# A change to a kernel

A Trainium2 kernel in raw Bass. Each change is traced through the code before it is run; then its result is given, and at the end why.

## The inputs

The reference program's inputs, by name, type and shape:

~~~text
x: float32 [32, 256, 320]
ctx_2048: float32 [32, 120, 512]
fside_S_0: float32 [256]
L0_xattn_W_q: float32 [320, 320]
L0_xattn_W_k: float32 [512, 320]
L0_xattn_W_v: float32 [512, 320]
L0_xattn_W_k_ip: float32 [512, 320]
L0_xattn_W_v_ip: float32 [512, 320]
L0_xattn_W_out: float32 [320, 320]
L0_xattn_b_out: float32 [320]
~~~

## The kernel

This version passes the check below. Parts that the changes do not touch are left out, as marked.

~~~python
import concourse.bass as bass
from concourse import mybir
from contextlib import ExitStack
B, S, C = 32, 256, 320
T_ALL, E = 120, 512
N_IP = 4
T = T_ALL - N_IP
H = 20
DH = C // H
SCALE = DH ** -0.5
SEM_SCALE = 0.5
EPS = 1e-12
P = 128
QB = S // P
KC, KE = 3, E // P
ROWS = [P, P, C - 2 * P]
PAIRS = H // 2
QUAD = 2 * DH
HU = 4
UNITS = H // HU * QB
ALL = B * UNITS
ZW = N_IP + 2 + DH
BLK = ZW + T + ZW
YW = ZW + T
CP = KC * P
KQ = 3
VG = 2
POWS = 5
BACK = 5
def cross_attention(nc, x, xt01, xt2, ctxt, ipt, mask, wq, wk, wv, wki, wvi, wo, bo,
                    ident_c, headmask_c, ipmask_c, out):
    f32, f32r = mybir.dt.float32, mybir.dt.float32r
    ALU = mybir.AluOpType
    ACT = mybir.ActivationFunctionType
    AX = mybir.AxisListType.X
    ctx = ExitStack()
    with ctx:
        def sb(name, shape, dt=f32):
            return ctx.enter_context(nc.sbuf_tensor(name, shape, dt))
        def ps(name, shape):
            return ctx.enter_context(nc.psum_tensor(name, shape, f32))
        def sem(name):
            return ctx.enter_context(nc.semaphore(name))
# ... lines 44 to 50 left out
        ipmask = sb("ipmask", [H * N_IP, C])
        smask = sb("smask", [P, QB])
        expo = sb("expo", [P, 1])
        scale_c = sb("scale_c", [P, 1])
        ipinv = sb("ipinv", [P, B * N_IP])
        kipT = sb("kipT", [P, KC, B * N_IP])
        kiphi = sb("kiphi", [P, KC, B * N_IP], f32r)
# ... lines 58 to 62 left out
        cT = [sb(f"cT{i}", [P, KE, T_ALL]) for i in range(2)]
        xn_both = sb("xn_both", [P, 2, QB, C])
        xn = [xn_both[:, i] for i in range(2)]
        viprep = [sb(f"viprep{i}", [H * N_IP, C]) for i in range(2)]
        xhi, xlo = sb("xhi", [P, KC, S], f32r), sb("xlo", [P, KC, S], f32r)
        chi, clo = sb("chi", [P, KE, T_ALL], f32r), sb("clo", [P, KE, T_ALL], f32r)
        qhi, qlo = sb("qhi", [P, KC, S], f32r), sb("qlo", [P, KC, S], f32r)
        khi, klo = sb("khi", [P, KC, T], f32r), sb("klo", [P, KC, T], f32r)
        kdhi, kdlo = sb("kdhi", [P, KC, 2, T_ALL], f32r), sb("kdlo", [P, KC, 2, T_ALL], f32r)
        qs = [sb(f"qs{i}", [P, PAIRS, S], f32r) for i in range(2)]
        ks = [sb(f"ks{i}", [P, PAIRS, 2 * T_ALL], f32r) for i in range(2)]
        rhs = [sb(f"rhs{i}", [T, H // 2, BLK]) for i in range(2)]
        vbd = [sb(f"vbd{i}", [H * N_IP, C]) for i in range(2)]
        rowmax = sb("rowmax", [P, 2, HU])
        shifted = sb("shifted", [P, 4, HU, T_ALL])
        prob = sb("prob", [P, 4, HU, T])
        probT = sb("probT", [T, 2, HU, P])
        yp = sb("yp", [P, 2, HU, T])
        norm2 = [sb(f"norm2{i}", [P, QB * H]) for i in range(2)]
        zlo = [sb(f"zlo{i}", [P, QB * H, ZW]) for i in range(2)]
        sip = [sb(f"sip{i}", [P, QB * H, N_IP]) for i in range(2)]
# ... lines 84 to 95 left out
        y = [y_both[:, i] for i in range(2)]
        def early(buffer, k, n):
            flat = buffer[:].rearrange("p a b -> p (a b)" if len(buffer.shape) == 3 else
                                       "p a b c -> p (a b c)")
            return flat[:, 0:k * n].rearrange("p (k n) -> p k n", k=k)
        Wk, Wv = early(prob, KE, CP), early(shifted, KE, C)
        ipT, ipT2 = early(zlo[0], KE, B * N_IP), early(zlo[1], KE, B * N_IP)
        Wki, Wvi, Wo = early(on_both, KE, C), early(y_both, KE, C), early(xn_both, KC, C)
        scoresP = [ps(f"scoresP{i}", [P, 512]) for i in range(2)]
        transP = ps("transP", [P, 512])
        sharedP = ps("sharedP", [P, 512])
        yP = [ps(f"yP{i}", [P, 2, 512]) for i in range(2)]
        vip_dram = nc.dram_tensor("vip_scratch", (B, N_IP, C), f32, kind="Internal").ap()
# ... lines 109 to 112 left out
        qs_in = [sem(f"qs_in{i}") for i in range(2)]
# ... lines 114 to 118 left out
        kip_split, kdip_ready = sem("kip_split"), sem("kdip_ready")
        ip_floor, ip_inv, kip_ready, vip_ready = (sem("ip_floor"), sem("ip_inv"), sem("kip_ready"),
                                                  sem("vip_ready"))
        scores_mm, max_done, shift_done, exp_done = (sem("scores_mm"), sem("max_done"),
                                                     sem("shift_done"), sem("exp_done"))
        trans_mm, probT_ready, y_mm, yp_done, zlo_done = (sem("trans_mm"), sem("probT_ready"),
                                                          sem("y_mm"), sem("yp_done"), sem("zlo_done"))
        sip_done = sem("sip_done")
        kq_mm, kq_free = sem("kq_mm"), sem("kq_free")
        vg_mm, vg_free = sem("vg_mm"), sem("vg_free")
        back_mm, back_free = sem("back_mm"), sem("back_free")
        g_copied, hi_done, kd_ready, vbd_ready = (sem("g_copied"), sem("hi_done"), sem("kd_ready"),
                                                  sem("vbd_ready"))
        split_hi, split_done, oT_done = sem("split_hi"), sem("split_done"), sem("oT_done")
        floor_done, rl_done, norm2c_done, rnorm_done, on_done = (
            sem("floor_done"), sem("rl_done"), sem("norm2c_done"),
            sem("rnorm_done"), sem("on_done"))
        cos_done, fused_done, fmax_done, fsh_done, fexp_done = (
            sem("cos_done"), sem("fused_done"), sem("fmax_done"), sem("fsh_done"), sem("fexp_done"))
# ... lines 138 to 140 left out
        N_WEIGHTS = 16 * 11
        N_CONSTS = 16 * 4
        def wait(eng, s, n):
            if not isinstance(n, int) or n > 0:
                eng.wait_ge(s, n)
        def is_unit(b, u):
            return not isinstance(b, int) or 0 <= UNITS * b + u < ALL
        def is_batch(b):
            return not isinstance(b, int) or 0 <= b < B
        def every_batch(eng, batch):
            for b in (-2, -1, 0, 1):
                batch(b, b % 2, b // 2)
            with eng.Fori(1, B // 2 - 2) as i:
                for par in range(2):
                    batch(i * 2 + par, par, i)
            for b in range(B - 4, B + 2):
                batch(b, b % 2, b // 2)
        def parts_in(s, pair):
            return s, 256 * (pair + 1)
        def slot(u):
            u %= UNITS
            return slice(u % QB * H + u // QB * HU, u % QB * H + u // QB * HU + HU)
        @block.sync
        def _(sp):
# ... lines 165 to 179 left out
            def load_batch(b, par):
                sp.dma_start(xT[par][:, 0:2, :], xt01[b]).then_inc(batch_in[par], 16)
                for half in range(2):
                    sp.dma_start(xT[par][ROWS[2] * half:ROWS[2] * (half + 1), 2, :], xt2[b]).then_inc(
                        batch_in[par], 16)
                sp.dma_start(cT[par][:], ctxt[b]).then_inc(batch_in[par], 16)
            def copy_parts(stack, hi, lo, parts, s):
                for r in range(P // QUAD):
                    n = len(range(r, PAIRS, P // QUAD))
                    for i, part in enumerate(parts):
                        src = (hi, lo)[part][QUAD * r:QUAD * (r + 1), 0:n]
                        if len(src.shape) == 4:
                            src = src.rearrange("p m e t -> p m (e t)")
                        sp.dma_start(stack[QUAD * i:QUAD * (i + 1), r:PAIRS:P // QUAD, :].bitcast(f32),
                                     src.bitcast(f32)).then_inc(s, 16)
            load_batch(0, 0)
            def batch(b, par, pair):
                if is_batch(b + 3):
                    wait(sp, split_done, 2 * (b + 2))
                    load_batch(b + 3, 1 - par)
                if isinstance(b, int) and b == -1:
                    sp.wait_ge(vip_ready, 1)
                    sp.dma_start(vip_dram.rearrange("b n c -> (b n) c"), vip[:]).then_inc(vip_out, 16)
                    sp.wait_ge(vip_out, 16)
                if is_batch(b):
                    wait(sp, vbd_ready, b - 1)
                    sp.dma_start(viprep[par][:], vip_dram[b].unsqueeze(0).broadcast_to(
                        [H, N_IP, C])).then_inc(vip_in[par], 16)
                    wait(sp, back_free, BACK * (b - 1))
                    sp.dma_start(xn[par][:], x[b].rearrange("(q p) c -> p q c", p=P)).then_inc(
                        xn_in[par], 16)
                if is_batch(b - 2):
                    wait(sp, back_free, BACK * (b - 1))
                    sp.dma_start(out[b - 2].rearrange("(q p) c -> p q c", p=P), y[par][:]).then_inc(
                        stored[par], 16)
                if is_batch(b + 2):
                    sp.wait_ge(kd_ready, b + 3)
                    copy_parts(ks[par], kdhi, kdlo, (0, 1, 0, 1), ks_in[par])
                    sp.wait_ge(kq_free, KQ * (b + 3))
                    copy_parts(qs[par], qhi, qlo, (0, 0, 1, 1), qs_in[par])
            every_batch(sp, batch)
            for par in range(2):
                sp.wait_ge(stored[par], 16 * (B // 2))
        @block.tensor
        def _(pe):
            mm, tr = nc.tensor.matmul, nc.tensor.transpose
            pe.wait_ge(preset, 1)
            pe.wait_ge(ip_squared, 1)
            for k in range(KE):
                last = mm(transP[:, 0:B * N_IP], ones[:], ipT2[:, k, :], start=k == 0, stop=k == KE - 1)
# ... lines 230 to 244 left out
            def products_of(dst, operands):
                for n, (stationary, moving) in enumerate(operands):
                    last = mm(dst, stationary, moving, start=n == 0, stop=n == len(operands) - 1)
                return last
            def kq(b, par, pair, piece):
                if not is_batch(b):
                    return
                if piece == 0:
                    wait(pe, back_free, BACK * (b - 3))
                    if isinstance(b, int) and 0 < b < 4:
                        pe.wait_ge(vg_free, VG * b)
                wait(pe, kq_free, KQ * b + piece)
                pe.wait_ge(split_done, 2 * b + (1 if piece == 0 else 2))
                if piece == 0:
                    for m in range(KC):
                        last = products_of(sharedP[:, m * T:(m + 1) * T], [
                            (w[:, k, m * P:(m + 1) * P], c[:, k, 0:T]) for k in range(KE)
                            for w, c in ((Wkhi, chi), (Wklo, chi), (Wkhi, clo))])
                else:
                    for m in (0, 1) if piece == 1 else (2,):
# ... lines 265 to 270 left out
            def vg(b, par, pair, piece):
                if not is_batch(b):
                    return
                if piece == 0:
                    pe.wait_ge(kq_free, KQ * (b + 1))
                wait(pe, vg_free, VG * b + piece)
                if piece == 0:
                    last = products_of(sharedP[0:T, 0:C], [
                        (c[:, k, 0:T], w[:, k, :]) for k in range(KE)
                        for c, w in ((chi, Wvhi), (chi, Wvlo), (clo, Wvhi))])
                else:
                    last = products_of(sharedP[0:T, 0:T_ALL], [
                        (c[:, k, 0:T], d[:, k, :]) for k in range(KE)
                        for c, d in ((chi, chi), (chi, clo), (clo, chi))])
                last.then_inc(vg_mm, 1)
            def back(b, par, pair, piece):
                if not is_batch(b):
                    return
                if piece == 0:
                    n = VG * (b + 4)
                    pe.wait_ge(vg_free, min(n, VG * B) if isinstance(n, int) else n)
                if piece == 0:
                    pe.wait_ge(pip_done, b + 1)
# ... lines 294 to 318 left out
            def scores(b, par, pair, u):
# ... lines 320 to 322 left out
                if u == 0:
                    pe.wait_ge(*parts_in(qs_in[par], pair))
                    pe.wait_ge(*parts_in(ks_in[par], pair))
                wait(pe, shift_done, UNITS * b + u - 1)
                for j in range(2):
                    last = mm(scoresP[u % 2][:, 2 * T_ALL * j:2 * T_ALL * (j + 1)],
                              qs[par][:, 2 * g + j, q * P:(q + 1) * P], ks[par][:, 2 * g + j, :],
                              start=True, stop=True)
                last.then_inc(scores_mm, 1)
            def transposes(b, par, u):
                if not is_unit(b, u):
                    return
                pe.wait_ge(exp_done, UNITS * b + u + 1)
                wait(pe, probT_ready, UNITS * b + u)
                for h in range(HU):
                    last = tr(transP[0:T, h * P:(h + 1) * P], prob[:, (2 * par + u) % 4, h, :], ident[:])
                last.then_inc(trans_mm, 1)
# ... lines 340 to 352 left out
            SHARED = [(vg, 1, 0), (vg, 1, 1), (back, -2, 0), (back, -2, 1), (back, -2, 2),
                      (back, -2, 3), (back, -2, 4), (kq, 2, 0), (kq, 2, 1), (kq, 2, 2)]
            def batch(b, par, pair):
                for u in range(UNITS):
                    what, off, piece = SHARED[u]
                    what(b + off, (par + off) % 2, pair + (par + off) // 2, piece)
                    if u + 2 < UNITS:
                        scores(b, par, pair, u + 2)
                    else:
                        scores(b + 1, 1 - par, pair + par, u + 2 - UNITS)
                    transposes(b, par, u)
                    if u:
                        products(b, par, u - 1)
                    else:
                        products(b - 1, 1 - par, UNITS - 1)
            every_batch(pe, batch)
        @block.scalar
        def _(act):
# ... lines 371 to 378 left out
            copy(kipT[0:ROWS[2], 2, :], sharedP[0:ROWS[2], 2 * P:3 * P]).then_inc(kip_ready, 1)
            act.wait_ge(ip_v_mm, 1)
            copy(vip[:], scoresP[0][:, 0:C]).then_inc(vip_ready, 1)
            def kq(b, par, pair, piece):
                if not is_batch(b):
                    return
                act.wait_ge(kq_mm, KQ * b + piece + 1)
                if piece == 0:
                    wait(act, kd_ready, b)
                    copy(khi[:], sharedP[:, 0:KC * T].rearrange("p (m t) -> p m t", m=KC)).then_inc(hi_done, 1)
                elif piece == 1:
                    if not isinstance(b, int) or b > 0:
                        act.wait_ge(*parts_in(qs_in[1 - par], pair - 1 + par))
                    copy(qhi[:, 0:2, :], sharedP[:, 0:2 * S].rearrange("p (m s) -> p m s", m=2)
                         ).then_inc(hi_done, 1)
                else:
                    copy(qhi[0:ROWS[2], 2, :], sharedP[0:ROWS[2], 0:S]).then_inc(hi_done, 1)
            def vg(b, par, pair, piece):
                if not is_batch(b):
                    return
                act.wait_ge(vg_mm, VG * b + piece + 1)
                if piece == 0:
                    wait(act, y_mm, UNITS * (b - 1))
                    for r in range(2):
                        at = r * YW + ZW - DH
                        last = copy(rhs[par][:, :, at:at + DH],
                                    sharedP[0:T, 0:C].rearrange("p (j r d) -> p r j d", r=2, d=DH)[:, r])
                    last.then_inc(vg_free, 1)
                else:
                    copy(rhs[par][:, :, ZW:YW], sharedP[0:T, 0:T].unsqueeze(1).broadcast_to(
                        [T, H // 2, T])).then_inc(g_copied, 1)
            def back(b, par, pair, piece):
                if not is_batch(b):
                    return
                if piece < 3:
                    act.wait_ge(back_mm, BACK * b + piece + 1)
                if piece == 0:
                    copy(pipT[:], sharedP[0:H * N_IP, 0:S]).then_inc(back_free, 1)
                elif piece == 1:
                    copy(oThi[:, 0:2, :], sharedP[:, 0:2 * S].rearrange("p (m s) -> p m s", m=2)
                         ).then_inc(oT_done, 1)
                elif piece == 2:
                    copy(oThi[0:ROWS[2], 2, :], sharedP[0:ROWS[2], 0:S]).then_inc(oT_done, 1)
            def split(b, par, pair, piece):
                if not is_batch(b):
                    return
                if piece == 0:
                    act.wait_ge(batch_in[par], 64 * (pair + 1))
                    wait(act, vg_mm, VG * b)
                    copy(chi[:], cT[par][:]).then_inc(split_hi, 1)
                else:
                    wait(act, kq_mm, KQ * b)
                    copy(xhi[:], xT[par][:]).then_inc(split_hi, 1)
            def evac_trans(b, par, u):
                if not is_unit(b, u):
                    return
                act.wait_ge(trans_mm, UNITS * b + u + 1)
                wait(act, y_mm, UNITS * b + u - 1)
                copy(probT[:, u % 2, :, :], transP[0:T, :].rearrange("t (h s) -> t h s", h=HU)
                     ).then_inc(probT_ready, 1)
            def exp_unit(b, par, u):
                if not is_unit(b, u):
                    return
                act.wait_ge(shift_done, UNITS * b + u + 1)
                wait(act, yp_done, UNITS * b + u - 3)
                nc.scalar.activation(prob[:, (2 * par + u) % 4, :, :], shifted[:, (2 * par + u) % 4, :, 0:T], ACT.Exp,
                                     scale=SCALE).then_inc(exp_done, 1)
            def evac_zlo(b, par, u):
                if not is_unit(b, u):
                    return
                act.wait_ge(yp_done, UNITS * b + u + 1)
                if u == 0:
                    wait(act, cos_done, b - 1)
                    wait(act, on_done, b - 1)
                z = yP[u % 2][:, :, 0:2 * YW]
                for r in range(2):
                    at = r * (YW + T)
                    dst = zlo[par][:, slot(u), :].rearrange("p (k r) z -> p r k z", r=2)[:, r]
                    last = copy(dst, z[:, :, at:at + ZW])
                last.then_inc(zlo_done, 1)
            SHARED = [(vg, 1, 0), (vg, 1, 1), (back, -2, 0), (back, -2, 1), (back, -2, 2),
                      (back, -2, 3), (back, -2, 4), (kq, 2, 0), (kq, 2, 1), (kq, 2, 2)]
            def batch(b, par, pair):
                for u in range(UNITS):
                    what, off, piece = SHARED[u]
                    what(b + off, (par + off) % 2, pair + (par + off) // 2, piece)
                    evac_trans(b, par, u)
                    if u + 1 < UNITS:
                        exp_unit(b, par, u + 1)
                    else:
                        exp_unit(b + 1, 1 - par, 0)
                    if u >= 2:
                        evac_zlo(b, par, u - 2)
                    else:
                        evac_zlo(b - 1, 1 - par, u - 2 + UNITS)
                    if u in (3, 4):
                        split(b + 2, par, pair + 1, u - 3)
                    if u == 8 and is_batch(b - 1):
                        act.wait_ge(fsh_done, b)
                        wait(act, pip_done, b - 1)
                        nc.scalar.activation(fexp[:], fsh[:], ACT.Exp).then_inc(fexp_done, 1)
            every_batch(act, batch)
        @block.vector
        def _(dve):
            v = nc.vector
            v.memset(ones[:], 1.0)
            for t in (khi, klo, kipT):
                v.memset(t[:].bitcast(f32), 0.0)
            for i in range(2):
                v.memset(rhs[i][:], 0.0)
# ... lines 489 to 496 left out
            dve.wait_ge(weights_in, N_WEIGHTS)
            v.tensor_tensor(ipT2[:], ipT[:], ipT[:], ALU.mult).then_inc(ip_squared, 1)
            whole = [(Wk[:], Wkhi[:], Wklo[:]), (Wq[:], Wqhi[:], Wqlo[:]), (Wv[:], Wvhi[:], Wvlo[:]),
                     (Wo[:, 0:2, :], Wohi[:, 0:2, :], Wolo[:, 0:2, :]),
                     (Wo[0:ROWS[2] + 1, 2, :], Wohi[0:ROWS[2] + 1, 2, :], Wolo[0:ROWS[2] + 1, 2, :])]
            for w, hi, _ in whole:
                last = v.tensor_copy(hi, w)
            last.then_inc(w_split, 1)
            dve.wait_ge(w_split, 1)
            for w, hi, lo in whole:
                last = v.tensor_tensor(lo, w, hi.bitcast(f32), ALU.subtract)
            last.then_inc(w_split, 1)
            dve.wait_ge(w_split, 2)
            low_rows = slice(ROWS[2], P)
            v.tensor_copy(Wqhi[low_rows, 2, :], Wqlo[low_rows, 2, :].bitcast(f32)).then_inc(w_split, 1)
            dve.wait_ge(kip_ready, 1)
            v.tensor_copy(kiphi[:], kipT[:]).then_inc(kip_split, 1)
            dve.wait_ge(kip_split, 1)
            v.tensor_tensor(kiplo[:], kipT[:], kiphi[:].bitcast(f32), ALU.subtract).then_inc(kip_split, 1)
            dve.wait_ge(ip_norm_mm, 1)
            v.tensor_scalar(ipinv[:], transP[:, 0:B * N_IP], EPS * EPS, 1.0 / SEM_SCALE ** 2,
                            ALU.max, ALU.mult).then_inc(ip_floor, 1)
            dve.wait_ge(consts_in, N_CONSTS)
            def softmax_shift(b, par, u):
                if not is_unit(b, u):
                    return
                sc = scoresP[u % 2][:, 0:HU * T_ALL].rearrange("p (h t) -> p h t", h=HU)
                dve.wait_ge(scores_mm, UNITS * b + u + 1)
                v.tensor_reduce(rowmax[:, u % 2, :], sc[:, :, 0:T], AX, ALU.max).then_inc(max_done, 1)
                dve.wait_ge(max_done, UNITS * b + u + 1)
                wait(dve, exp_done, UNITS * b + u - 3)
                wait(dve, sip_done, UNITS * b + u - 3)
                v.tensor_tensor(shifted[:, (2 * par + u) % 4, :, :], sc, rowmax[:, u % 2, :].unsqueeze(2).broadcast_to(
                    [P, HU, T_ALL]), ALU.subtract).then_inc(shift_done, 1)
            def y_times_p(b, par, u):
                if not is_unit(b, u):
                    return
                dve.wait_ge(y_mm, UNITS * b + u + 1)
                if u == 0:
                    wait(dve, norm2c_done, b - 1)
                for h in range(HU):
                    at = ZW + h % 2 * T
                    i = slot(u).start + h
                    last = v.scalar_tensor_tensor(yp[:, u % 2, h, :], yP[u % 2][:, h // 2, at:at + T], 1.0,
                                                  prob[:, (2 * par + u) % 4, h, :], ALU.mult, ALU.mult,
                                                  accum_out=norm2[par][:, i:i + 1])
                last.then_inc(yp_done, 1)
            def low_part(b, par, pair, piece):
                if not is_batch(b):
                    return
                dve.wait_ge(hi_done, 3 * b + piece + 1)
                if piece == 0:
                    wait(dve, kd_ready, b)
                    last = v.tensor_tensor(klo[:], sharedP[:, 0:KC * T].rearrange("p (m t) -> p m t", m=KC),
                                           khi[:].bitcast(f32), ALU.subtract)
                elif piece == 1:
                    if not isinstance(b, int) or b > 0:
                        dve.wait_ge(*parts_in(qs_in[1 - par], pair - 1 + par))
                    last = v.tensor_tensor(qlo[:, 0:2, :], sharedP[:, 0:2 * S].rearrange("p (m s) -> p m s", m=2),
                                           qhi[:, 0:2, :].bitcast(f32), ALU.subtract)
                else:
                    last = v.tensor_tensor(qlo[0:ROWS[2], 2, :], sharedP[0:ROWS[2], 0:S],
                                           qhi[0:ROWS[2], 2, :].bitcast(f32), ALU.subtract)
                last.then_inc(kq_free, 1)
            def z_columns(b, par):
                if not is_batch(b):
                    return
                dve.wait_ge(g_copied, b + 1)
                if isinstance(b, int) and b == 0:
                    dve.wait_ge(ip_inv, 1)
                for r in range(2):
                    at = r * YW
                    last = v.tensor_tensor(
                        rhs[par][:, :, at:at + N_IP],
                        sharedP[0:T, T:T_ALL].unsqueeze(1).broadcast_to([T, H // 2, N_IP]),
                        ipinv[0:T, bass.ds(b * N_IP, N_IP)].unsqueeze(1).broadcast_to([T, H // 2, N_IP]),
                        ALU.mult)
                last.then_inc(vg_free, 1)
# ... lines 575 to 586 left out
            def per_head(t):
                return t[:].unsqueeze(2).broadcast_to([P, QB * H, N_IP])
            def ip_scores(b, par):
                if not is_batch(b):
                    return
                dve.wait_ge(rnorm_done, POWS * (b + 1))
                v.tensor_tensor(cosn[:], zlo[par][:, :, 0:N_IP], per_head(rnorm), ALU.mult).then_inc(cos_done, 1)
                dve.wait_ge(cos_done, b + 1)
                dve.wait_ge(sip_done, UNITS * (b + 1))
                v.tensor_tensor(fused[:], sip[par][:], cosn[:], ALU.add).then_inc(fused_done, 1)
                dve.wait_ge(fused_done, b + 1)
                v.tensor_reduce(fmax[:], fused[:], AX, ALU.max).then_inc(fmax_done, 1)
                dve.wait_ge(fmax_done, b + 1)
                wait(dve, fexp_done, b)
                v.tensor_tensor(fsh[:], fused[:], per_head(fmax), ALU.subtract).then_inc(fsh_done, 1)
            def ip_probs(b, par):
                if not is_batch(b):
# ... lines 604 to 616 left out
            def low_output(b, piece):
                if not is_batch(b):
                    return
                dve.wait_ge(oT_done, 2 * b + piece)
                if piece == 1:
                    v.tensor_tensor(oTlo[:, 0:2, :], sharedP[:, 0:2 * S].rearrange("p (m s) -> p m s", m=2),
                                    oThi[:, 0:2, :].bitcast(f32), ALU.subtract).then_inc(back_free, 1)
                else:
                    v.tensor_tensor(oTlo[0:ROWS[2], 2, :], sharedP[0:ROWS[2], 0:S],
                                    oThi[0:ROWS[2], 2, :].bitcast(f32), ALU.subtract).then_inc(back_free, 1)
            def output(b, par, pair, q):
                if not is_batch(b):
                    return
                dve.wait_ge(back_mm, BACK * b + 4 + q)
                if q == 0:
                    dve.wait_ge(xn_in[par], 16 * (pair + 1))
                    wait(dve, stored[par], 16 * pair)
                v.tensor_tensor(y[par][:, q, :], sharedP[:, 0:C], xn[par][:, q, :], ALU.add).then_inc(back_free, 1)
            def batch(b, par, pair):
                for u in range(UNITS):
                    if u >= 2:
                        y_times_p(b, par, u - 2)
                    else:
                        y_times_p(b - 1, 1 - par, u - 2 + UNITS)
                    if u + 1 < UNITS:
                        softmax_shift(b, par, u + 1)
                    else:
                        softmax_shift(b + 1, 1 - par, 0)
                    if u == 1:
                        z_columns(b + 1, 1 - par)
                    if u == 2:
                        norms(b - 1, 1 - par)
                    if u in (3, 4):
                        low_output(b - 2, u - 2)
                    if u in (5, 6):
                        output(b - 2, par, pair - 1, u - 5)
                    if u in (7, 8, 9):
                        low_part(b + 2, par, pair + 1, u - 7)
                    if u == 8:
                        ip_scores(b - 1, 1 - par)
                    if u == 9:
                        ip_probs(b - 1, 1 - par)
            every_batch(dve, batch)
        @block.gpsimd
        def _(pool):
            g = nc.gpsimd
            def spread(dst, k, n):
                return g.tensor_tensor(dst, k.unsqueeze(2).broadcast_to([P, KC, 2, n]),
                                       headmask[:].unsqueeze(1).unsqueeze(3).broadcast_to([P, KC, 2, n]),
                                       ALU.mult)
            g.memset(scale_c[:], SCALE)
            g.memset(expo[:], -0.5).then_inc(expo_set, 1)
            pool.wait_ge(expo_set, 1)
            pool.wait_ge(ip_floor, 1)
            g.tensor_tensor(ipinv[:], ipinv[:], expo[:].broadcast_to([P, B * N_IP]), ALU.pow).then_inc(ip_inv, 1)
            pool.wait_ge(consts_in, N_CONSTS)
            pool.wait_ge(kip_split, 2)
            spread(kdiphi[:], kiphi[:].bitcast(f32), B * N_IP)
            spread(kdiplo[:], kiplo[:].bitcast(f32), B * N_IP).then_inc(kdip_ready, 1)
            pool.wait_ge(kdip_ready, 1)
            def ip_columns(b, par, u):
                if not is_unit(b, u):
                    return
                pool.wait_ge(shift_done, UNITS * b + u + 1)
                if u == 0:
                    wait(pool, fused_done, b - 1)
                g.tensor_tensor(sip[par][:, slot(u), :], shifted[:, (2 * par + u) % 4, :, T:T_ALL],
                                scale_c[:].unsqueeze(2).broadcast_to([P, HU, N_IP]), ALU.mult).then_inc(sip_done, 1)
            def divide(b, par):
                if not is_batch(b):
                    return
                pool.wait_ge(rl_done, b + 1)
                wait(pool, back_mm, BACK * (b - 1))
                g.tensor_tensor(on[par][:].rearrange("p q (h d) -> p (q h) d", d=DH),
                                zlo[par][:, :, ZW - DH:ZW],
                                rl[:].unsqueeze(2).broadcast_to([P, QB * H, DH]), ALU.mult).then_inc(on_done, 1)
            def split(b, par, piece):
                if not is_batch(b):
                    return
                pool.wait_ge(split_hi, 2 * b + piece + 1)
                if piece == 0:
                    g.tensor_tensor(clo[:], cT[par][:], chi[:].bitcast(f32), ALU.subtract).then_inc(split_done, 1)
                else:
                    g.tensor_tensor(xlo[:], xT[par][:], xhi[:].bitcast(f32), ALU.subtract).then_inc(split_done, 1)
            def k_blocks(b, par, pair):
                if not is_batch(b):
                    return
                pool.wait_ge(kq_free, KQ * b + 1)
                if not isinstance(b, int) or b > 0:
                    pool.wait_ge(*parts_in(ks_in[1 - par], pair - 1 + par))
                spread(kdhi[:, :, :, 0:T], khi[:].bitcast(f32), T)
                spread(kdlo[:, :, :, 0:T], klo[:].bitcast(f32), T)
                cols = bass.ds(b * N_IP, N_IP)
                for m in range(KC):
                    g.tensor_copy(kdhi[:, m, :, T:T_ALL], kdiphi[:, m, :, cols].bitcast(f32))
                    last = g.tensor_copy(kdlo[:, m, :, T:T_ALL], kdiplo[:, m, :, cols].bitcast(f32))
                last.then_inc(kd_ready, 1)
            def vip_blocks(b, par, pair):
                if not is_batch(b):
                    return
                pool.wait_ge(vip_in[par], 16 * (pair + 1))
                wait(pool, back_mm, BACK * (b - 1))
                g.tensor_tensor(vbd[par][:], viprep[par][:], ipmask[:], ALU.mult).then_inc(vbd_ready, 1)
            def batch(b, par, pair):
                for u in range(UNITS):
                    if u + 1 < UNITS:
                        ip_columns(b, par, u + 1)
                    else:
                        ip_columns(b + 1, 1 - par, 0)
                    if u == 8:
                        k_blocks(b + 2, par, pair + 1)
                    if 3 <= u < 3 + POWS and is_batch(b - 1):
                        if u == 3:
                            pool.wait_ge(norm2c_done, b)
                            wait(pool, cos_done, b - 1)
                        w = QB * H // POWS
                        cols = slice(w * (u - 3), w * (u - 2))
                        g.tensor_tensor(rnorm[:, cols], norm2c[:, cols], expo[:].broadcast_to([P, w]),
                                        ALU.pow).then_inc(rnorm_done, 1)
                    if u in (4, 5):
                        split(b + 2, par, u - 4)
                    if u == 6:
                        divide(b - 1, 1 - par)
                    if u == 0:
                        vip_blocks(b - 1, 1 - par, pair - 1 + par)
            every_batch(pool, batch)
def kernel(**inputs):
# ... lines 744 to 768 left out
    for name, a in arrays.items():
        a = np.ascontiguousarray(a)
        ins[f"in_{name}"] = a
        args.append(nc.dram_tensor(f"in_{name}", a.shape, mybir.dt.from_np(a.dtype), kind="ExternalInput").ap())
    args.append(nc.dram_tensor("out_y", (B, S, C), mybir.dt.float32, kind="ExternalOutput").ap())
# ... lines 774 to 777 left out
~~~

## The check

Each version is built for the chip and then run in the instruction-level simulator with its race detector on. The run must end, and the outputs must be finite and agree with the reference within bounds. A version can fail by a data race, a semaphore race, a deadlock, NaN or inf, wrong values, a read of memory that it has not written, or a refusal by the build. The simulator fills memory that was never written with NaN and refuses most reads of bytes that still belong to an earlier tile.

## Change 1, to the kernel above

~~~diff
--- before.py
+++ after.py
@@ -51,7 +51,6 @@
         ipmask = sb("ipmask", [H * N_IP, C])
         smask = sb("smask", [P, QB])
         expo = sb("expo", [P, 1])
-        scale_c = sb("scale_c", [P, 1])
         ipinv = sb("ipinv", [P, B * N_IP])
         kipT = sb("kipT", [P, KC, B * N_IP])
         kiphi = sb("kiphi", [P, KC, B * N_IP], f32r)
@@ -65,19 +64,19 @@
         xn = [xn_both[:, i] for i in range(2)]
         viprep = [sb(f"viprep{i}", [H * N_IP, C]) for i in range(2)]
         xhi, xlo = sb("xhi", [P, KC, S], f32r), sb("xlo", [P, KC, S], f32r)
-        chi, clo = sb("chi", [P, KE, T_ALL], f32r), sb("clo", [P, KE, T_ALL], f32r)
-        qhi, qlo = sb("qhi", [P, KC, S], f32r), sb("qlo", [P, KC, S], f32r)
+        chi, clo = sb("chi", [P, KE, P], f32r), sb("clo", [P, KE, P], f32r)
+        qhi = [sb(f"qhi{i}", [P, KC, S], f32r) for i in range(2)]
+        qlo = [sb(f"qlo{i}", [P, KC, S], f32r) for i in range(2)]
         khi, klo = sb("khi", [P, KC, T], f32r), sb("klo", [P, KC, T], f32r)
         kdhi, kdlo = sb("kdhi", [P, KC, 2, T_ALL], f32r), sb("kdlo", [P, KC, 2, T_ALL], f32r)
         qs = [sb(f"qs{i}", [P, PAIRS, S], f32r) for i in range(2)]
         ks = [sb(f"ks{i}", [P, PAIRS, 2 * T_ALL], f32r) for i in range(2)]
         rhs = [sb(f"rhs{i}", [T, H // 2, BLK]) for i in range(2)]
         vbd = [sb(f"vbd{i}", [H * N_IP, C]) for i in range(2)]
-        rowmax = sb("rowmax", [P, 2, HU])
-        shifted = sb("shifted", [P, 4, HU, T_ALL])
+        negmax = sb("negmax", [P, 2, HU])
         prob = sb("prob", [P, 4, HU, T])
         probT = sb("probT", [T, 2, HU, P])
-        yp = sb("yp", [P, 2, HU, T])
+        yp = sb("yp", [P, HU, T])
         norm2 = [sb(f"norm2{i}", [P, QB * H]) for i in range(2)]
         zlo = [sb(f"zlo{i}", [P, QB * H, ZW]) for i in range(2)]
         sip = [sb(f"sip{i}", [P, QB * H, N_IP]) for i in range(2)]
@@ -98,7 +97,7 @@
             flat = buffer[:].rearrange("p a b -> p (a b)" if len(buffer.shape) == 3 else
                                        "p a b c -> p (a b c)")
             return flat[:, 0:k * n].rearrange("p (k n) -> p k n", k=k)
-        Wk, Wv = early(prob, KE, CP), early(shifted, KE, C)
+        Wk, Wv = early(prob, KE, CP), sb("Wv", [P, KE, C])
         ipT, ipT2 = early(zlo[0], KE, B * N_IP), early(zlo[1], KE, B * N_IP)
         Wki, Wvi, Wo = early(on_both, KE, C), early(y_both, KE, C), early(xn_both, KC, C)
         scoresP = [ps(f"scoresP{i}", [P, 512]) for i in range(2)]
@@ -119,16 +118,15 @@
         kip_split, kdip_ready = sem("kip_split"), sem("kdip_ready")
         ip_floor, ip_inv, kip_ready, vip_ready = (sem("ip_floor"), sem("ip_inv"), sem("kip_ready"),
                                                   sem("vip_ready"))
-        scores_mm, max_done, shift_done, exp_done = (sem("scores_mm"), sem("max_done"),
-                                                     sem("shift_done"), sem("exp_done"))
+        scores_mm, max_done, exp_done = sem("scores_mm"), sem("max_done"), sem("exp_done")
         trans_mm, probT_ready, y_mm, yp_done, zlo_done = (sem("trans_mm"), sem("probT_ready"),
                                                           sem("y_mm"), sem("yp_done"), sem("zlo_done"))
-        sip_done = sem("sip_done")
         kq_mm, kq_free = sem("kq_mm"), sem("kq_free")
         vg_mm, vg_free = sem("vg_mm"), sem("vg_free")
         back_mm, back_free = sem("back_mm"), sem("back_free")
-        g_copied, hi_done, kd_ready, vbd_ready = (sem("g_copied"), sem("hi_done"), sem("kd_ready"),
+        g_copied, k_low, kd_ready, vbd_ready = (sem("g_copied"), sem("k_low"), sem("kd_ready"),
                                                   sem("vbd_ready"))
+        q_low = sem("q_low")
         split_hi, split_done, oT_done = sem("split_hi"), sem("split_done"), sem("oT_done")
         floor_done, rl_done, norm2c_done, rnorm_done, on_done = (
             sem("floor_done"), sem("rl_done"), sem("norm2c_done"),
@@ -215,8 +213,8 @@
                 if is_batch(b + 2):
                     sp.wait_ge(kd_ready, b + 3)
                     copy_parts(ks[par], kdhi, kdlo, (0, 1, 0, 1), ks_in[par])
-                    sp.wait_ge(kq_free, KQ * (b + 3))
-                    copy_parts(qs[par], qhi, qlo, (0, 0, 1, 1), qs_in[par])
+                    sp.wait_ge(q_low, 2 * (b + 3))
+                    copy_parts(qs[par], qhi[par], qlo[par], (0, 0, 1, 1), qs_in[par])
             every_batch(sp, batch)
             for par in range(2):
                 sp.wait_ge(stored[par], 16 * (B // 2))
@@ -257,8 +255,8 @@
                 pe.wait_ge(split_done, 2 * b + (1 if piece == 0 else 2))
                 if piece == 0:
                     for m in range(KC):
-                        last = products_of(sharedP[:, m * T:(m + 1) * T], [
-                            (w[:, k, m * P:(m + 1) * P], c[:, k, 0:T]) for k in range(KE)
+                        last = products_of(sharedP[:, m * P:(m + 1) * P], [
+                            (w[:, k, m * P:(m + 1) * P], c[:, k, :]) for k in range(KE)
                             for w, c in ((Wkhi, chi), (Wklo, chi), (Wkhi, clo))])
                 else:
                     for m in (0, 1) if piece == 1 else (2,):
@@ -279,7 +277,7 @@
                         (c[:, k, 0:T], w[:, k, :]) for k in range(KE)
                         for c, w in ((chi, Wvhi), (chi, Wvlo), (clo, Wvhi))])
                 else:
-                    last = products_of(sharedP[0:T, 0:T_ALL], [
+                    last = products_of(sharedP[0:T, 0:P], [
                         (c[:, k, 0:T], d[:, k, :]) for k in range(KE)
                         for c, d in ((chi, chi), (chi, clo), (clo, chi))])
                 last.then_inc(vg_mm, 1)
@@ -323,7 +321,7 @@
                 if u == 0:
                     pe.wait_ge(*parts_in(qs_in[par], pair))
                     pe.wait_ge(*parts_in(ks_in[par], pair))
-                wait(pe, shift_done, UNITS * b + u - 1)
+                wait(pe, exp_done, UNITS * b + u - 1)
                 for j in range(2):
                     last = mm(scoresP[u % 2][:, 2 * T_ALL * j:2 * T_ALL * (j + 1)],
                               qs[par][:, 2 * g + j, q * P:(q + 1) * P], ks[par][:, 2 * g + j, :],
@@ -385,14 +383,18 @@
                 act.wait_ge(kq_mm, KQ * b + piece + 1)
                 if piece == 0:
                     wait(act, kd_ready, b)
-                    copy(khi[:], sharedP[:, 0:KC * T].rearrange("p (m t) -> p m t", m=KC)).then_inc(hi_done, 1)
+                    k = sharedP[:, 0:KC * P].rearrange("p (m t) -> p m t", m=KC)[:, :, 0:T]
+                    copy(khi[:], k)
+                    copy(klo[:].bitcast(f32), k).then_inc(kq_free, 1)
                 elif piece == 1:
-                    if not isinstance(b, int) or b > 0:
-                        act.wait_ge(*parts_in(qs_in[1 - par], pair - 1 + par))
-                    copy(qhi[:, 0:2, :], sharedP[:, 0:2 * S].rearrange("p (m s) -> p m s", m=2)
-                         ).then_inc(hi_done, 1)
+                    if not isinstance(b, int) or b > 1:
+                        act.wait_ge(*parts_in(qs_in[par], pair - 1))
+                    q = sharedP[:, 0:2 * S].rearrange("p (m s) -> p m s", m=2)
+                    copy(qhi[par][:, 0:2, :], q)
+                    copy(qlo[par][:, 0:2, :].bitcast(f32), q).then_inc(kq_free, 1)
                 else:
-                    copy(qhi[0:ROWS[2], 2, :], sharedP[0:ROWS[2], 0:S]).then_inc(hi_done, 1)
+                    copy(qhi[par][0:ROWS[2], 2, :], sharedP[0:ROWS[2], 0:S])
+                    copy(qlo[par][0:ROWS[2], 2, :].bitcast(f32), sharedP[0:ROWS[2], 0:S]).then_inc(kq_free, 1)
             def vg(b, par, pair, piece):
                 if not is_batch(b):
                     return
@@ -425,7 +427,7 @@
                 if piece == 0:
                     act.wait_ge(batch_in[par], 64 * (pair + 1))
                     wait(act, vg_mm, VG * b)
-                    copy(chi[:], cT[par][:]).then_inc(split_hi, 1)
+                    copy(chi[:, :, 0:T_ALL], cT[par][:]).then_inc(split_hi, 1)
                 else:
                     wait(act, kq_mm, KQ * b)
                     copy(xhi[:], xT[par][:]).then_inc(split_hi, 1)
@@ -439,10 +441,16 @@
             def exp_unit(b, par, u):
                 if not is_unit(b, u):
                     return
-                act.wait_ge(shift_done, UNITS * b + u + 1)
+                act.wait_ge(max_done, UNITS * b + u + 1)
                 wait(act, yp_done, UNITS * b + u - 3)
-                nc.scalar.activation(prob[:, (2 * par + u) % 4, :, :], shifted[:, (2 * par + u) % 4, :, 0:T], ACT.Exp,
-                                     scale=SCALE).then_inc(exp_done, 1)
+                if u == 0:
+                    wait(act, fused_done, b - 1)
+                sc = scoresP[u % 2][:, 0:HU * T_ALL].rearrange("p (h t) -> p h t", h=HU)
+                copy(sip[par][:, slot(u), :], sc[:, :, T:T_ALL])
+                for h in range(HU):
+                    last = nc.scalar.activation(prob[:, (2 * par + u) % 4, h, :], sc[:, h, 0:T], ACT.Exp,
+                                                bias=negmax[:, u % 2, h:h + 1])
+                last.then_inc(exp_done, 1)
             def evac_zlo(b, par, u):
                 if not is_unit(b, u):
                     return
@@ -460,13 +468,13 @@
                       (back, -2, 3), (back, -2, 4), (kq, 2, 0), (kq, 2, 1), (kq, 2, 2)]
             def batch(b, par, pair):
                 for u in range(UNITS):
-                    what, off, piece = SHARED[u]
-                    what(b + off, (par + off) % 2, pair + (par + off) // 2, piece)
-                    evac_trans(b, par, u)
                     if u + 1 < UNITS:
                         exp_unit(b, par, u + 1)
                     else:
                         exp_unit(b + 1, 1 - par, 0)
+                    what, off, piece = SHARED[u]
+                    what(b + off, (par + off) % 2, pair + (par + off) // 2, piece)
+                    evac_trans(b, par, u)
                     if u >= 2:
                         evac_zlo(b, par, u - 2)
                     else:
@@ -482,7 +490,7 @@
         def _(dve):
             v = nc.vector
             v.memset(ones[:], 1.0)
-            for t in (khi, klo, kipT):
+            for t in (khi, klo, kipT, chi, clo):
                 v.memset(t[:].bitcast(f32), 0.0)
             for i in range(2):
                 v.memset(rhs[i][:], 0.0)
@@ -499,12 +507,13 @@
             whole = [(Wk[:], Wkhi[:], Wklo[:]), (Wq[:], Wqhi[:], Wqlo[:]), (Wv[:], Wvhi[:], Wvlo[:]),
                      (Wo[:, 0:2, :], Wohi[:, 0:2, :], Wolo[:, 0:2, :]),
                      (Wo[0:ROWS[2] + 1, 2, :], Wohi[0:ROWS[2] + 1, 2, :], Wolo[0:ROWS[2] + 1, 2, :])]
-            for w, hi, _ in whole:
-                last = v.tensor_copy(hi, w)
+            scales = [1.0, SCALE, 1.0, 1.0, 1.0]
+            for (w, hi, _), scale in zip(whole, scales):
+                last = v.tensor_scalar(hi, w, scale, None, ALU.mult)
             last.then_inc(w_split, 1)
             dve.wait_ge(w_split, 1)
-            for w, hi, lo in whole:
-                last = v.tensor_tensor(lo, w, hi.bitcast(f32), ALU.subtract)
+            for (w, hi, lo), scale in zip(whole, scales):
+                last = v.scalar_tensor_tensor(lo, w, scale, hi.bitcast(f32), ALU.mult, ALU.subtract)
             last.then_inc(w_split, 1)
             dve.wait_ge(w_split, 2)
             low_rows = slice(ROWS[2], P)
@@ -517,47 +526,28 @@
             v.tensor_scalar(ipinv[:], transP[:, 0:B * N_IP], EPS * EPS, 1.0 / SEM_SCALE ** 2,
                             ALU.max, ALU.mult).then_inc(ip_floor, 1)
             dve.wait_ge(consts_in, N_CONSTS)
-            def softmax_shift(b, par, u):
+            def row_max(b, par, u):
                 if not is_unit(b, u):
                     return
                 sc = scoresP[u % 2][:, 0:HU * T_ALL].rearrange("p (h t) -> p h t", h=HU)
                 dve.wait_ge(scores_mm, UNITS * b + u + 1)
-                v.tensor_reduce(rowmax[:, u % 2, :], sc[:, :, 0:T], AX, ALU.max).then_inc(max_done, 1)
-                dve.wait_ge(max_done, UNITS * b + u + 1)
-                wait(dve, exp_done, UNITS * b + u - 3)
-                wait(dve, sip_done, UNITS * b + u - 3)
-                v.tensor_tensor(shifted[:, (2 * par + u) % 4, :, :], sc, rowmax[:, u % 2, :].unsqueeze(2).broadcast_to(
-                    [P, HU, T_ALL]), ALU.subtract).then_inc(shift_done, 1)
+                wait(dve, exp_done, UNITS * b + u - 1)
+                v.tensor_reduce(negmax[:, u % 2, :], sc[:, :, 0:T], AX, ALU.max, negate=True
+                                ).then_inc(max_done, 1)
             def y_times_p(b, par, u):
                 if not is_unit(b, u):
                     return
                 dve.wait_ge(y_mm, UNITS * b + u + 1)
+                wait(dve, yp_done, UNITS * b + u)
                 if u == 0:
                     wait(dve, norm2c_done, b - 1)
                 for h in range(HU):
                     at = ZW + h % 2 * T
                     i = slot(u).start + h
-                    last = v.scalar_tensor_tensor(yp[:, u % 2, h, :], yP[u % 2][:, h // 2, at:at + T], 1.0,
+                    last = v.scalar_tensor_tensor(yp[:, h, :], yP[u % 2][:, h // 2, at:at + T], 1.0,
                                                   prob[:, (2 * par + u) % 4, h, :], ALU.mult, ALU.mult,
                                                   accum_out=norm2[par][:, i:i + 1])
                 last.then_inc(yp_done, 1)
-            def low_part(b, par, pair, piece):
-                if not is_batch(b):
-                    return
-                dve.wait_ge(hi_done, 3 * b + piece + 1)
-                if piece == 0:
-                    wait(dve, kd_ready, b)
-                    last = v.tensor_tensor(klo[:], sharedP[:, 0:KC * T].rearrange("p (m t) -> p m t", m=KC),
-                                           khi[:].bitcast(f32), ALU.subtract)
-                elif piece == 1:
-                    if not isinstance(b, int) or b > 0:
-                        dve.wait_ge(*parts_in(qs_in[1 - par], pair - 1 + par))
-                    last = v.tensor_tensor(qlo[:, 0:2, :], sharedP[:, 0:2 * S].rearrange("p (m s) -> p m s", m=2),
-                                           qhi[:, 0:2, :].bitcast(f32), ALU.subtract)
-                else:
-                    last = v.tensor_tensor(qlo[0:ROWS[2], 2, :], sharedP[0:ROWS[2], 0:S],
-                                           qhi[0:ROWS[2], 2, :].bitcast(f32), ALU.subtract)
-                last.then_inc(kq_free, 1)
             def z_columns(b, par):
                 if not is_batch(b):
                     return
@@ -592,7 +582,7 @@
                 dve.wait_ge(rnorm_done, POWS * (b + 1))
                 v.tensor_tensor(cosn[:], zlo[par][:, :, 0:N_IP], per_head(rnorm), ALU.mult).then_inc(cos_done, 1)
                 dve.wait_ge(cos_done, b + 1)
-                dve.wait_ge(sip_done, UNITS * (b + 1))
+                dve.wait_ge(exp_done, UNITS * (b + 1))
                 v.tensor_tensor(fused[:], sip[par][:], cosn[:], ALU.add).then_inc(fused_done, 1)
                 dve.wait_ge(fused_done, b + 1)
                 v.tensor_reduce(fmax[:], fused[:], AX, ALU.max).then_inc(fmax_done, 1)
@@ -634,14 +624,14 @@
                 v.tensor_tensor(y[par][:, q, :], sharedP[:, 0:C], xn[par][:, q, :], ALU.add).then_inc(back_free, 1)
             def batch(b, par, pair):
                 for u in range(UNITS):
+                    if u + 1 < UNITS:
+                        row_max(b, par, u + 1)
+                    else:
+                        row_max(b + 1, 1 - par, 0)
                     if u >= 2:
                         y_times_p(b, par, u - 2)
                     else:
                         y_times_p(b - 1, 1 - par, u - 2 + UNITS)
-                    if u + 1 < UNITS:
-                        softmax_shift(b, par, u + 1)
-                    else:
-                        softmax_shift(b + 1, 1 - par, 0)
                     if u == 1:
                         z_columns(b + 1, 1 - par)
                     if u == 2:
@@ -650,8 +640,6 @@
                         low_output(b - 2, u - 2)
                     if u in (5, 6):
                         output(b - 2, par, pair - 1, u - 5)
-                    if u in (7, 8, 9):
-                        low_part(b + 2, par, pair + 1, u - 7)
                     if u == 8:
                         ip_scores(b - 1, 1 - par)
                     if u == 9:
@@ -664,7 +652,6 @@
                 return g.tensor_tensor(dst, k.unsqueeze(2).broadcast_to([P, KC, 2, n]),
                                        headmask[:].unsqueeze(1).unsqueeze(3).broadcast_to([P, KC, 2, n]),
                                        ALU.mult)
-            g.memset(scale_c[:], SCALE)
             g.memset(expo[:], -0.5).then_inc(expo_set, 1)
             pool.wait_ge(expo_set, 1)
             pool.wait_ge(ip_floor, 1)
@@ -674,14 +661,6 @@
             spread(kdiphi[:], kiphi[:].bitcast(f32), B * N_IP)
             spread(kdiplo[:], kiplo[:].bitcast(f32), B * N_IP).then_inc(kdip_ready, 1)
             pool.wait_ge(kdip_ready, 1)
-            def ip_columns(b, par, u):
-                if not is_unit(b, u):
-                    return
-                pool.wait_ge(shift_done, UNITS * b + u + 1)
-                if u == 0:
-                    wait(pool, fused_done, b - 1)
-                g.tensor_tensor(sip[par][:, slot(u), :], shifted[:, (2 * par + u) % 4, :, T:T_ALL],
-                                scale_c[:].unsqueeze(2).broadcast_to([P, HU, N_IP]), ALU.mult).then_inc(sip_done, 1)
             def divide(b, par):
                 if not is_batch(b):
                     return
@@ -695,16 +674,26 @@
                     return
                 pool.wait_ge(split_hi, 2 * b + piece + 1)
                 if piece == 0:
-                    g.tensor_tensor(clo[:], cT[par][:], chi[:].bitcast(f32), ALU.subtract).then_inc(split_done, 1)
+                    g.tensor_tensor(clo[:, :, 0:T_ALL], cT[par][:], chi[:, :, 0:T_ALL].bitcast(f32), ALU.subtract).then_inc(split_done, 1)
                 else:
                     g.tensor_tensor(xlo[:], xT[par][:], xhi[:].bitcast(f32), ALU.subtract).then_inc(split_done, 1)
+            def low_q(b, par, piece):
+                if not is_batch(b):
+                    return
+                pool.wait_ge(kq_free, KQ * b + 1 + piece)
+                t = (slice(0, P), slice(0, 2)) if piece == 1 else (slice(0, ROWS[2]), slice(2, 3))
+                g.tensor_tensor(qlo[par][t], qlo[par][t].bitcast(f32), qhi[par][t].bitcast(f32),
+                                ALU.subtract).then_inc(q_low, 1)
             def k_blocks(b, par, pair):
                 if not is_batch(b):
                     return
                 pool.wait_ge(kq_free, KQ * b + 1)
+                wait(pool, scores_mm, UNITS * (b - 1))
+                g.tensor_tensor(klo[:], klo[:].bitcast(f32), khi[:].bitcast(f32), ALU.subtract).then_inc(k_low, 1)
                 if not isinstance(b, int) or b > 0:
                     pool.wait_ge(*parts_in(ks_in[1 - par], pair - 1 + par))
                 spread(kdhi[:, :, :, 0:T], khi[:].bitcast(f32), T)
+                pool.wait_ge(k_low, b + 1)
                 spread(kdlo[:, :, :, 0:T], klo[:].bitcast(f32), T)
                 cols = bass.ds(b * N_IP, N_IP)
                 for m in range(KC):
@@ -719,12 +708,11 @@
                 g.tensor_tensor(vbd[par][:], viprep[par][:], ipmask[:], ALU.mult).then_inc(vbd_ready, 1)
             def batch(b, par, pair):
                 for u in range(UNITS):
-                    if u + 1 < UNITS:
-                        ip_columns(b, par, u + 1)
-                    else:
-                        ip_columns(b + 1, 1 - par, 0)
                     if u == 8:
                         k_blocks(b + 2, par, pair + 1)
+                    if u == 9:
+                        low_q(b + 2, par, 1)
+                        low_q(b + 2, par, 2)
                     if 3 <= u < 3 + POWS and is_batch(b - 1):
                         if u == 3:
                             pool.wait_ge(norm2c_done, b)
~~~

### Trace

1. Hunks in order.
- `scale_c` is removed. `chi`, `clo` go from 120 to 128 columns. `qhi`, `qlo` become pairs indexed by `par`. `shifted` and `rowmax` are replaced by `negmax`. `yp` loses its two slots.
- `Wv` leaves the `shifted` alias for its own SBUF.
- Semaphores `shift_done`, `sip_done`, `hi_done` go; `k_low`, `q_low` come.
- SP: the `qs` copy waits on `q_low`.
- PE: `kq` piece 0 uses 128 columns per m; `vg` piece 1 writes 128 columns; `scores` waits on `exp_done`.
- ACT: `kq` copies each PSUM result twice and increments `kq_free`; `exp_unit` reads `scoresP`, writes `sip` and four exps; it moves to the front of each trip.
- DVE: chi/clo memset, SCALE folded into Wq, `row_max`, single-slot `yp`, `low_part` removed, `ip_scores` waits on `exp_done`.
- Pool: `ip_columns` removed, `low_q` added, `k_blocks` subtracts klo and waits on `scores_mm`.

2. SBUF per partition. Added: Wv 5120, second q pair 2·3·256·4 = 6144, chi/clo 256. Removed: shifted 7680, one yp slot 1856, scale_c 4. Growth is 1980 B; rowmax and negmax match. Several allocations are left out, so the total cannot be formed. The printed buffers are large, so a small risk remains.

3. Padding columns. Who writes `chi[:, :, 120:128]` before `c[:, k, :]` reads them? The DVE memset loop now includes chi and clo. Is it ordered before ACT's `copy(chi[:, :, 0:T_ALL], ...)`? ACT first waits `ip_v_mm`, PE work behind `pe.wait_ge(preset, 1)`. The `preset` increment is in a left-out DVE line; PE relies on it for `ones`. Pool's clo write follows `split_hi`. The bytes are zero, and later copies never touch them.

4. Shapes. `kq` piece 0 fills 3·128 = 384 fp32 columns, under 512. ACT takes `[:, :, 0:T]` of each 128 block, which matches khi's 116. `vg` piece 1 writes 0:128; readers take 0:116 and 116:120. Both fit one bank.

5. Arithmetic. DH = 16, so SCALE = 0.25, exact. Wqhi = round(0.25·Wq), Wqlo = 0.25·Wq − Wqhi; the low-row copy follows from the scaled Wqlo. Scores therefore carry SCALE. `exp(sc + negmax)` equals the old exp(SCALE·(s − max)). `sip` now lacks the row-max shift; does that matter? `fsh` subtracts `fmax` over the four columns before Exp, so a shift common to a head cancels. `negate=True` must give −max; its name and use agree.

6. `scoresP` banks. Unit u: PE writes bank u%2 and increments `scores_mm`; DVE waits for 10b+u+1; ACT waits `max_done` 10b+u+1; PE's unit u+2 waits `exp_done` ≥ 10b+u+1. For b=0: unit 2 waits for 1, which is unit 0; unit 9 waits for 8, unit 7. The three engines thus take turns on a bank. The Trainium skill's PSUM page says that even two reads from different engines collide in one bank and quadrant; here DVE's read ends before ACT's begins.

7. `negmax` slot u%2: `row_max` waits `exp_done` ≥ 10b+u−1, which covers unit u−2, its last reader. `prob` slot: ACT waits `yp_done` ≥ 10b+u−3, covering unit u−4. `yp` single slot: `wait(dve, yp_done, UNITS * b + u)` finishes the previous unit first.

8. `sip`. `exp_unit` at u=0 waits `fused_done` ≥ b−1, covering batch b−2, the last reader of `sip[par]`. `ip_scores(b)` waits `exp_done` ≥ 10(b+1). The increment sits on the last exp, later than the sip copy; ACT is described as strict FIFO, and the copy is an ordinary engine instruction.

9. k path. ACT writes khi, klo, then increments `kq_free`. Pool's in-place klo subtraction waits 3b+1. Its result is awaited by `k_low` ≥ b+1 before the kdlo spread. ACT's next overwrite waits `kd_ready` ≥ b, so batch b−1 has been spread.

10. Removed `ip_columns`: which waits left with it? At u=8 it made Pool wait for unit 9's shift, hence for unit 9's scores, before `k_blocks(b+2)` released `kd_ready` and SP overwrote `ks[par]`. PE issues `kq(b+2,0)` before scores(b,9), so `kq_free` alone does not cover that read. The new `wait(pool, scores_mm, UNITS * (b - 1))`, called with b+2, gives 10(b+1): batch 2 waits for 10, batch 31 for 300. The `ks` overwrite is closed. `qs[par]` follows the same `kd_ready` wait on SP.

11. q path. ACT piece 1 for b>1 waits `qs_in[par]` ≥ 256·pair: batch 2 waits 256, all 16 DMAs of batch 0. Batches 0 and 1 use fresh buffers. Pool's `low_q` waits 3b+2 and 3b+3; SP waits `q_low` ≥ 2(b+3), i.e. 2 for batch 0 and 64 for batch 31. Are unwritten rows 64:128 of m=2 read? For r=2,3, n=2, so no. With r=0,1 the rows are 0:64, written by piece 2.

12. `sharedP`. DVE's k/q reads are gone; PE's next piece waits `kq_free`, now incremented after ACT's second copy, which follows the first on the same queue. Three increments per batch remain, KQ=3. `vg` still waits 3(b+1).

13. Deadlock. ACT trip u: exp(u+1) needs row_max(u+1), DVE's first action at u, which needs scores(u+1) from PE trip u−1. PE's scores(u+2) needs exp(u), from ACT trip u−1. At u=9, exp(b+1,0) needs `fused_done` ≥ b, from DVE u=8, whose rnorm comes from Pool trips up to 7. Pool u=8 needs scores(b,9), PE trip 7, needing exp(7), ACT trip 6. `low_q(b+2,2)` needs ACT's u=9 piece, which needs scores(b+1,0), fed by the previous batch's `q_low`. At b=−2, kq(0) feeds low_q(0), then qs_in, then scores(0,0) in batch −1. No cycle appears.

14. Operands. Pool touches SBUF only. `klo` and `qlo` take raw fp32 through a bitcast, then an f32r result; chi/clo zeros reach PE after a bitcast memset, and zero is unchanged by rounding. `tensor_scalar(..., scale, None, ALU.mult)` has one op, and a None second scalar is plausible. `bias` is a [P,1] SBUF operand. The Trainium skill does not say more about either builder call.

15. Other left-out bodies (norms, products, ip_probs, back) are not guessed at. The riskiest access is SP's overwrite of `ks[par]` after `ip_columns` went; the `scores_mm` wait closes it. What remains is SBUF total and builder acceptance. The forecast is a pass.

Verdict before the run: it passes the check (chance of passing: 80 in 100).

### Result

The version passed the check.

## Why change 1 passed

A near version failed with a data race:

~~~text
RaceCondition: Single-core race (core 0)
WRITE(yp) without proper synchronization with prior op WRITE(yp) which is DVE instruction #40, but this WRITE is only synchronized with DVE instructions through #36.
Prior Instruction I-4519 : DVE TensorScalarPtr wait:S[y_mm]>=1 out=[dt.float32@yp_set:[[116, 128], [1, 116]], dt.float32@norm20_set:[[40, 128], [1, 1]]] in=[dt.float32@yP0_set+22:[[1024, 128], [1, 116]], 1, dt.float32@prob_set:[[1856, 128], [1, 116]]] op0=AluOpType.mult reverse0=False op1=AluOpType.mult reverse1=False apply_transpose=False is_tensor_scalar_addr=False is_scalar_tensor_tensor=True is_tensor_tensor_scan=False negate_second_output=False 
[cut]
~~~

From that version to this one:

~~~diff
--- before.py
+++ after.py
@@ -77,5 +77,5 @@
         prob = sb("prob", [P, 4, HU, T])
         probT = sb("probT", [T, 2, HU, P])
-        yp = sb("yp", [P, T])
+        yp = sb("yp", [P, HU, T])
         norm2 = [sb(f"norm2{i}", [P, QB * H]) for i in range(2)]
         zlo = [sb(f"zlo{i}", [P, QB * H, ZW]) for i in range(2)]
@@ -539,4 +539,5 @@
                     return
                 dve.wait_ge(y_mm, UNITS * b + u + 1)
+                wait(dve, yp_done, UNITS * b + u)
                 if u == 0:
                     wait(dve, norm2c_done, b - 1)
@@ -544,5 +545,5 @@
                     at = ZW + h % 2 * T
                     i = slot(u).start + h
-                    last = v.scalar_tensor_tensor(yp[:], yP[u % 2][:, h // 2, at:at + T], 1.0,
+                    last = v.scalar_tensor_tensor(yp[:, h, :], yP[u % 2][:, h // 2, at:at + T], 1.0,
                                                   prob[:, (2 * par + u) % 4, h, :], ALU.mult, ALU.mult,
                                                   accum_out=norm2[par][:, i:i + 1])
@@ -688,4 +689,5 @@
                     return
                 pool.wait_ge(kq_free, KQ * b + 1)
+                wait(pool, scores_mm, UNITS * (b - 1))
                 g.tensor_tensor(klo[:], klo[:].bitcast(f32), khi[:].bitcast(f32), ALU.subtract).then_inc(k_low, 1)
                 if not isinstance(b, int) or b > 0:
~~~

The place most easily broken is the `yp` scratch, which the change cuts from two unit slots to one. `y_times_p` issues four `scalar_tensor_tensor` writes with a semaphore increment only on the last. In the passing version `yp[:, h, :]` gives each head its own 116 columns, so the four need no order among themselves. `wait(dve, yp_done, UNITS * b + u)` then orders the next unit's reuse after every earlier unit.

The near version had `yp = sb("yp", [P, T])` and wrote `yp[:]` for every head. Its message names WRITE(yp) against WRITE(yp), with the prior I-4519 as DVE instruction #40 and synchronization only through #36. I-4519 waits `y_mm` >= 1 and reads `yP0_set+22`, which is unit 0, head 0. The second instruction is cut off; likely it is head 1, since nothing waits between the heads.

The deciding rule comes from the message: issue order on DVE does not excuse two unsynchronized writes to one address. Printed code uses only the `accum_out` columns in `norm2` and never reads `yp`, so on a chip the overwrite would likely be harmless (not run).

The trace in hindsight. The forecast was right. Step 7 came nearest to the near version's fault: it closed reuse between units with the `yp_done` wait, but did not say that `yp[:, h, :]` separates the four heads inside a unit. Step 10 closed the other real risk: `UNITS * (b - 1)` makes batch 2 wait for 10 and batch 31 for 300. The pass settles the space total of step 2, whose growth recounts to 1980 B, and the builder's acceptance of the None scalar in step 14. Step 3 rested on the left-out `preset` increment; steps 5 and 14 guessed at `negate=True` and None.

To carry over. When a scratch output of DVE loses slots in a raw Bass kernel, check both reuse between iterations and the writes inside one iteration, even on that one engine and even if only `accum_out` is used: each pair needs disjoint bytes, or a wait or an explicit drain.
